# A change to a kernel

A Trainium2 kernel in raw Bass. Each change is traced through the code before it is run; then its result is given, and at the end why.

## The inputs

From the reference program:

~~~python
kernel_name = 'mk_prb_d2_jaxref_r8_09b2d6'
~~~

The reference program's inputs, by name, type and shape:

~~~text
L0_attn_x: float32 [8, 512, 128]
L0_attn_norm_w: float32 [128]
L0_attn_Wq: float32 [128, 128]
L0_attn_Wk: float32 [128, 128]
L0_attn_Wv: float32 [128, 128]
L0_attn_Wqf: float32 [8, 16]
L0_attn_Wkf: float32 [8, 16]
L0_attn_Wout: float32 [256, 128]
L0_ffn_w1_w: float32 [512, 128]
L0_ffn_w1_s: float32 [512]
L0_ffn_w2_w: float32 [512, 128]
L0_ffn_w2_s: float32 [512]
L0_ffn_h1_w: float32 [512, 512]
L0_ffn_h1_s: float32 [512]
L0_ffn_h2_w: float32 [512, 512]
L0_ffn_h2_s: float32 [512]
L0_ffn_w3_w: float32 [128, 512]
L0_ffn_w3_s: float32 [128]
L1_attn_Wq: float32 [128, 128]
L1_attn_bq: float32 [128]
L1_attn_Wk: float32 [128, 128]
L1_attn_bk: float32 [128]
L1_attn_Wv: float32 [128, 128]
L1_attn_bv: float32 [128]
L1_attn_Wo: float32 [128, 128]
L1_attn_bo: float32 [128]
L1_attn_ln_gamma: float32 [128]
L1_attn_ln_beta: float32 [128]
L1_ffn_Wg: float32 [8, 128]
L1_ffn_W1: float32 [8, 128, 512]
L1_ffn_b1: float32 [8, 512]
L1_ffn_W2: float32 [8, 512, 128]
L1_ffn_b2: float32 [8, 128]
~~~

## The kernel

This version passes the check below. Parts that the changes do not touch are left out, as marked.

~~~python
from contextlib import ExitStack
import math
import concourse.bass as bass
from concourse import mybir
F32 = mybir.dt.float32
F32R = mybir.dt.float32r
BF16 = mybir.dt.bfloat16
I32 = mybir.dt.int32
U32 = mybir.dt.uint32
ALU = mybir.AluOpType
ACT = mybir.ActivationFunctionType
AX_X = mybir.AxisListType.X
P = 128
NB, T = 8, 512
FIRST, LAST = 0, NB - 1
NT = T // P
H, D = 16, 8
G, HG = 4, 4
ROWS = 32
FC = 4
E = 8
WIN = 64
WQ = P + WIN
LIN, CAUSAL, SLIDE = range(3)
# ... lines 25 to 27 left out
SCALE = float(D) ** -0.5
TRI_AT = {0: 0, 1: 512, 3: 896, 2: 1024}
TRI_N = {j: T - P * j for j in range(NT)}
PROBS = 1280
SLIDE_AT = {j: WQ * j for j in range(NT)}
# ... lines 33 to 40 stand in the diff
STRIDE = NB * T + P
TILES = NB * T // P + E - 1
AFTER = E * STRIDE
REGION = AFTER + P * E
NOWHERE = 1 << 16
XB, OB, WB = 8, 4, 4
def tri_units(tag):
    return [f"{tag}{u}" for p in range(H // 2) for u in (f"{2 * p}a", f"{2 * p}b", f"{2 * p + 1}a", f"{2 * p + 1}b", f"_{p}")]
def slide_units(tag):
    return [f"{tag}{h}{u}" for h in range(H) for u in "ab"]
GROUP = 10
# ... lines 52 to 58 stand in the diff
    return BEHIND + min(len(SMAX_UNITS) - BEHIND, 5 * (n + 1) // 6)
LIN_WEIGH, LIN_TURN = {16: 0, 26: 1, 36: 2}, {23: 0, 33: 1}
CAUSAL_WEIGH, CAUSAL_TURN = {16: 0, 26: 1, 36: 2}, {23: 0, 33: 1}
SLIDE_WEIGH, SLIDE_TURN = {12: 0, 20: 1, 30: 2}, {17: 0, 25: 1}
def linear_order(before):
    def linear(m):
# ... lines 65 to 74 stand in the diff
            m += 1
    for n in range(BEHIND):
        units += [SMAX_UNITS[n]] + linear(m)
# ... lines 78 to 80 left out
def causal_order(before):
    units, s = [], BEHIND
# ... lines 83 to 94 left out
    units = []
# ... lines 96 to 107 left out
def dense_order(this, after):
    units = ["h1_0"] if after else []
# ... lines 110 to 113 left out
    units += [f"cols{SLIDE}"] if this else []
    units += ["h2_0"] if after else []
    units += ["mixed_first"] if this else []
# ... lines 117 to 122 stand in the diff
    for n in range(PAIRS):
        units += [CMAX_UNITS[n]] + (["gatesT"] if n == 7 else [])
# ... lines 125 to 128 left out
PARTS = {"opening": (False, False, True), "first": (False, True, True), "steady": (True, True, True), "last": (True, True, False),
# ... lines 130 to 146 left out
SHAPES = {
# ... lines 148 to 157 left out
def build(nc, dram, out):
    with ExitStack() as ctx:
# ... lines 160 to 165 left out
        norm_w, gamma, beta, bq1, bk1 = (sb(n + "_s", [P, 1]) for n in ("norm_w", "gamma", "beta", "bq1", "bk1"))
        w1T, w2T = sb("w1T_s", [P, T]), sb("w2T_s", [P, T])
        h1T, h2T, w3T = sb("h1T_s", [P, FC, T]), sb("h2T_s", [P, FC, T]), sb("w3T_s", [P, FC, P])
        s1, s2, sh1, sh2 = (sb(n + "_s", [P, FC]) for n in ("s1", "s2", "sh1", "sh2"))
        bv1, bo1 = (sb(n + "_s", [P, P]) for n in ("bv1", "bo1"))
        wq1, wk1, wv1, wo1 = (sb(n + "_s", [P, P]) for n in ("wq1", "wk1", "wv1", "wo1"))
# ... lines 172 to 179 left out
        x_in, xa, xs, xn, hrow = (sb(n, [P, NT, P]) for n in ("x_in", "xa", "xs", "xn", "hrow"))
        xnT, hT = sb("xnT_s", [P, T]), sb("hT_s", [P, T])
        bn, mv, pw, rs = sb("bn", [P, NT, 6]), sb("mv", [P, NT, 2]), sb("pw", [P, 2, NT]), sb("rs", [P, 2, NT])
        Q2, K2b = sb("Q2", [P, G, T], F32R), sb("K2", [P, H, T], F32R)
# ... lines 184 to 205 left out
            Q1, QM, K1 = sb("Q1", [P, G, T], F32R, early), sb("QM", [P, G, T], F32R, early), sb("K1", [P, H, T], F32R, early)
        W1, W2 = sb("W1_s", [P, E, T]), sb("W2_s", [P, E, FC, P])
        w_in, w_out = sb("w_in", [P, WB, T]), sb("w_out", [P, WB, T])
        hidden_a, hidden_b = ([probs[:, n + c // 2, LOW + T * (c % 2):LOW + T * (c % 2 + 1)] for c in range(FC)] for n in (0, 2))
        hidden_c = [probs[:, 2 + c // 3, T * (c % 3):T * (c % 3 + 1)] for c in range(FC)]
        spare = sb("spare", [P, T // 2])
        masked = [x.bitcast(BF16)[:, T * n:T * (n + 1)]
# ... lines 213 to 217 left out
        tile_xT = late[:, XB * ROW + OB * P:XB * ROW + (OB + 2) * P].rearrange("p (n c) -> p n c", c=P)
        tile_b1 = late[:, XB * ROW + (OB + 2) * P:XB * ROW + (OB + 2) * P + WB * FC].rearrange("p (n c) -> p n c", c=FC)
# ... lines 220 to 230 stand in the diff
            "cleared": 0, "slots_set": 0, "keys1_cleared": 0, "keys2_cleared": 0, "setup_pe": 0, "setup_dve": 0, "setup_done": 0,
            "x_loaded": 16, "stored": 16, "xa_ready": 1, "y_init": 1,
# ... lines 233 to 244 stand in the diff
        for n in range(XB):
            counts[f"tile_loaded{n}"] = 0
# ... lines 247 to 250 left out
        S = {name: ctx.enter_context(nc.semaphore(name)) for name in counts}
        def due(name, sequence, count):
            (b, ahead), each = sequence, counts[name]
            return b * each + (ahead * each + count)
        def in_bank(run, unit):
            part, b = run
# ... lines 257 to 262 left out
        def full_sem(run, unit):
            return S[f"full{PLACE[run[0]][unit][0]}"]
        def taken_sem(run, unit):
            return S[f"taken{PLACE[run[0]][unit][0]}"]
        def full_at(run, unit):
            return in_bank(run, unit) + 1
        def taken_at(run, unit):
            return in_bank(run, unit) + 1
        def bank_of(run, unit):
            return bank[PLACE[run[0]][unit][0]]
# ... lines 273 to 281 left out
        x_v = dram["x"].rearrange("b (t p) d -> b p t d", p=P)
        out_v = out.rearrange("b (t p) d -> b p t d", p=P)
# ... lines 284 to 289 stand in the diff
            setup_loads = [(wqfT, dram["wqfT"]), (wkfT, dram["wkfT"]), (wqT, dram["wqT"]), (blocks, dram["blocks"]), (ident[:, :], dram["ident"])]
            for dst, src in setup_loads:
                sp.dma_start(dst, src).then_inc(S["setup_weights"], 16)
            first_loads = [(wq[:, :], dram["wq"]), (wk[:, :], dram["wk"]), (wv[:, :], dram["wv"]), (norm_w[:, :], dram["norm_w"]),
                           (w1T[:, :], dram["w1T"]), (w2T[:, :], dram["w2T"]), (s1[:, :], dram["s1"]), (s2[:, :], dram["s2"]),
                           (causal_f, dram["causal_neg"]), (slide_f, dram["slide_neg"])]
            for dst, src in first_loads:
# ... lines 297 to 309 stand in the diff
                for s in slots:
# ... lines 311 to 317 stand in the diff
                else:
                    sp.dma_start(to[:, :, :].bitcast(F32), scratch[name].rearrange("(g i) r t -> (i r) g t", i=HG)).then_inc(S[f"slots_{name}"], 16)
# ... lines 320 to 328 stand in the diff
            def place_max(run, unit, mrow, to, sem):
                sp.wait_ge(taken_sem(run, unit), taken_at(run, unit))
                for i in range(HG):
                    row = ROWS * i + 3 * D
                    sp.dma_start(to[row:row + 1, :, :].rearrange("p g (n t) -> p (g n) t", t=P).bitcast(F32),
                                 mrow[G * NT * i:G * NT * (i + 1), :].bitcast(F32)).then_inc(S[sem], 16)
            def store(run, result_of):
                sp.wait_ge(taken_sem(run, "mixed_causal"), taken_at(run, "mixed_causal"))
                sp.sem_inc(S["unread"], 1)
                sp.dma_start(out_v[result_of], y[:, :, :]).then_inc(S["stored"], 16)
            def load_x(after_norm_of, which):
                sp.wait_ge(S["xa_ready"], due("xa_ready", after_norm_of, 1))
                sp.sem_inc(S["unread"], 1)
                sp.wait_ge(S["xn1"], due("xn1", after_norm_of, 1))
                sp.sem_inc(S["unread"], 1)
                sp.wait_ge(S["hrow1"], due("hrow1", after_norm_of, 1))
                sp.sem_inc(S["unread"], 1)
                sp.dma_start(x_in[:, :, :], x_v[which]).then_inc(S["x_loaded"], 16)
            def body(run, before, this, after):
                part, b = run
# ... lines 349 to 352 left out
                if after:
                    for name in ("q1", "k1", "qm1"):
                        split_and_send(run, (b, 1), name)
# ... lines 356 to 359 left out
                if after:
                    if this:
                        sp.wait_ge(taken_sem(run, SLIDE_UNITS[-1]), taken_at(run, SLIDE_UNITS[-1]))
# ... lines 363 to 381 stand in the diff
                place_max(("tail", NB), "causal_max", mrow_c, Q2, "placed_c")
                store(("tail", NB), LAST)
            def load_experts():
                sp.wait_ge(S["heads_out2"], due("heads_out2", (LAST, 0), G))
                sp.dma_start(W1[:, :, :], dram["W1"].rearrange("e p n -> p e n")).then_inc(S["expert_weights"], 16)
                sp.dma_start(W2[:, :, :, :].rearrange("p e c n -> p (e c) n"), dram["W2"].rearrange("e (c p) n -> p (e c) n", p=P))\
                    .then_inc(S["expert_weights"], 16)
            def load_tiles():
                sp.wait_ge(S["lists_ready"], 1)
                sp.wait_ge(S["rows_sent"], due("rows_sent", (LAST, 0), NT * K2 * 16))
                sp.wait_ge(S["pads_sent"], 16 * K2 * E)
                sp.wait_ge(S["after_sent"], 16 * K2 * E)
                for i in range(K2 * TILES):
                    if i >= XB:
                        sp.wait_ge(S[f"tile_added{(i - XB) % OB}"], 16 * ((i - XB) // OB + 1))
                    row = sp.value_load(list_r[0:1, i:i + 1], min_val=0, max_val=K2 * REGION - P)
                    sp.dma_start(tile_rows[:, i % XB, :], sorted_rows[bass.ds(row, P), :]).then_inc(S[f"tile_loaded{i % XB}"], 16)
# ... lines 399 to 414 left out
        def _(pe):
            def to_bank(run, unit):
                free = in_bank(run, unit)
                if not isinstance(free, int) or free > 0:
                    pe.wait_ge(taken_sem(run, unit), free)
                return bank_of(run, unit)
            def wait_taken(run, unit):
                pe.wait_ge(taken_sem(run, unit), taken_at(run, unit))
            def turn(run, unit, tile, rows=P):
                to = to_bank(run, unit)
                for t in range(NT):
                    mm = pe.transpose(to[0:rows, t * P:(t + 1) * P], tile(t), ident[:, :])
# ... lines 427 to 429 left out
            def project_rows(run, unit, x, w, n=P):
                to = to_bank(run, unit)
                for t in range(NT):
                    mm = pe.matmul(to[:, t * n:(t + 1) * n], x[:, t * P:(t + 1) * P], w, start=True, stop=True)
                mm.then_inc(full_sem(run, unit), 1)
            def dense(run, unit, w, src, c, parts=range(FC)):
                to = bank_of(run, unit) if parts[0] else to_bank(run, unit)
                for k in parts:
                    mm = pe.matmul(to[:, :], w[:, k, c * P:(c + 1) * P], src[k], start=(k == 0), stop=(k == FC - 1))
                if parts[-1] == FC - 1:
                    mm.then_inc(full_sem(run, unit), 1)
            def scores_into(run, unit, parts):
                to = to_bank(run, unit)
                for at, left, right in parts:
                    mm = pe.matmul(to[:, at:at + right.shape[1]], left, right, start=True, stop=True, skip_group_check=True)
# ... lines 445 to 447 left out
            def slide_max(run, n):
                h, parts = n // 2, []
                for j in (2 * (n % 2), 2 * (n % 2) + 1):
                    first = 0 if j == 0 else P * j - WIN
                    parts.append((WQ * (j % 2), q_part(Q1, h, P * j, P), K1[:, h, first:P * (j + 1)]))
                scores_into(run, SMAX_UNITS[n], parts)
            def causal_max(run, n):
                def part(h, j, at):
# ... lines 456 to 463 left out
            def tri_scores(run, units, keys, buf, n):
                def part(h, j, at):
# ... lines 466 to 478 left out
            def weigh(sequence, kind, g, other=None):
# ... lines 480 to 483 left out
                else:
                    pe.wait_ge(S[f"masked{kind}"], due(f"masked{kind}", sequence, 2 * g + 2))
                if g:
                    pe.wait_ge(S[f"heads_copied{kind}"], due(f"heads_copied{kind}", sequence, g))
                elif other:
                    pe.wait_ge(S[f"heads_copied{other[0]}"], due(f"heads_copied{other[0]}", other[1], G))
                starts, widths, head = (SLIDE_AT, SLIDE_N, NT * WQ) if kind == SLIDE else (TRI_AT, TRI_N, PROBS)
                for j in range(NT):
                    for i in range(HG):
                        at = head * (i % 2) + starts[j]
                        mm = pe.matmul(heads[ROWS * i:ROWS * i + D + 1, P * j:P * j + widths[j]],
                                       V[:, j, HG * g + i, :], slot_of(kind, 2 * g + i // 2)[:, at:at + widths[j]],
                                       start=(j == 0), stop=(j == NT - 1), skip_group_check=True)
                mm.then_inc(S[f"heads_out{kind}"], 1)
            def turn_heads(run, sequence, kind, g):
                pe.wait_ge(S[f"heads_copied{kind}"], due(f"heads_copied{kind}", sequence, g + 1))
                turn(run, f"rows{kind}_{g}", lambda t: ot[:, g % 2, t * P:(t + 1) * P])
            def turn_attn(run, kind):
                wait_taken(run, f"rows{kind}_{G - 1}")
                turn(run, f"cols{kind}", lambda t: attn[:, t, :])
            def turn_max(run, unit, mx, last):
                wait_taken(run, last)
                pe.transpose(to_bank(run, unit)[:, 0:P], mx[:, :], ident[:, :]).then_inc(full_sem(run, unit), 1)
            def mix_causal(run):
                wait_taken(run, f"cols{CAUSAL}")
                to = to_bank(run, "mixed_causal")
                for t in range(NT):
                    o = to[:, t * P:(t + 1) * P]
                    pe.matmul(o, gatesT[:, t * P:(t + 1) * P], b2[:, :], start=True, stop=False)
                    mm = pe.matmul(o, attnT[:, CAUSAL, t * P:(t + 1) * P], wo1[:, :], start=False, stop=True)
                mm.then_inc(full_sem(run, "mixed_causal"), 1)
            def mix_first(run):
                for kind in (LIN, SLIDE):
                    wait_taken(run, f"cols{kind}")
                to = to_bank(run, "mixed_first")
                for t in range(NT):
# ... lines 520 to 532 stand in the diff
                width = (NT + 1) * K2 * E
                pe.matmul(to[:, 0:width], before_p[:, :], picks[:, :, :].rearrange("p t n -> p (t n)"), start=True, stop=False, skip_group_check=True)
                for t in range(NT):
                    at = (t + 1) * K2 * E
                    mm = pe.matmul(to[:, at:width].rearrange("p (t n) -> p t n", n=K2 * E), ones[:, :],
                                   picks[:, t, :].unsqueeze(1).to_broadcast([P, NT - t, K2 * E]), start=False, stop=t == NT - 1, skip_group_check=True)
                mm.then_inc(full_sem(run, "prefix"), 1)
# ... lines 540 to 542 left out
            def linear_stage(run, before):
                _, b = run
                now, previous = (b, 0), (b, -1)
                def linear(m):
                    tri_scores(run, LIN_UNITS, K1, QM, m)
                    if m in LIN_WEIGH:
                        weigh(now, LIN, LIN_WEIGH[m], (SLIDE, previous) if before else None)
                    if m in LIN_TURN:
                        turn_heads(run, now, LIN, LIN_TURN[m])
                pe.wait_ge(S["slots_k1"], due("slots_k1", now, PLACED))
                pe.wait_ge(S["slots_qm1"], due("slots_qm1", now, 16))
                for m in range(LEAD):
# ... lines 555 to 573 stand in the diff
                        linear(m)
                        m += 1
                pe.wait_ge(S["slots_q1"], due("slots_q1", now, 16))
                for n in range(BEHIND):
                    slide_max(run, n)
                    linear(m)
# ... lines 580 to 582 left out
            def causal_stage(run, before):
                _, b = run
                now, previous = (b, 0), (b, -1)
                if before:
                    pe.wait_ge(S["placed_c"], due("placed_c", previous, PLACED))
# ... lines 588 to 646 left out
            def dense_stage(run, this, after):
# ... lines 648 to 680 left out
                if this:
# ... lines 682 to 686 left out
                    project(run, "k2", wk1[:, :], hT[:, :])
                    project(run, "q2", wq1[:, :], hT[:, :])
                    if after:
                        dense(run, "h2_2", h2T, hidden_b, 2, range(3, FC))
                    pe.wait_ge(S["xn2"], due("xn2", now, 1))
                    turn(run, "xnT2", lambda t: xn[:, t, :])
# ... lines 693 to 703 stand in the diff
                        turn_gates(run, previous)
                turn_max(run, "causal_max", mx_c, CMAX_UNITS[-1])
                pe.wait_ge(S["placed_c"], due("placed_c", previous, PLACED))
                for n in range(PAIRS):
                    tri_scores(run, CAUSAL_UNITS, K2b, Q2, n)
# ... lines 709 to 720 left out
            def tile_in(i):
# ... lines 722 to 725 left out
                for c in range(FC):
                    mm = pe.matmul(tile_hidden_bank(i)[:, c * P:(c + 1) * P], w_in[:, i % WB, c * P:(c + 1) * P], tile_xT[:, i % 2, :], start=True, stop=True)
                mm.then_inc(S["tile_hidden_full"], 1)
            def tile_back(i):
# ... lines 730 to 732 left out
                for c in range(FC):
                    mm = pe.matmul(tile_out_bank(i), tile_hidden[i % 2][:, c * P:(c + 1) * P], w_out[:, i % WB, c * P:(c + 1) * P],
                                   start=c == 0, stop=c == FC - 1)
                mm.then_inc(S["tile_out_full"], 1)
# ... lines 737 to 776 left out
        def _(act):
            def evacuate(run, unit, to, func, scale=1.0, bias=0.0):
                act.wait_ge(full_sem(run, unit), full_at(run, unit))
                return act.activation(to, bank_of(run, unit)[:, :], func, scale=scale, bias=bias)
            def split_hi(run, sequence, name, bias=0.0):
                evacuate(run, name, parts_of[name][0], ACT.Identity, bias=bias).then_inc(S[f"hi_{name}"], 1)
            def probs_from(run, unit, to, func, scale, bias, n=512):
                act.wait_ge(full_sem(run, unit), full_at(run, unit))
# ... lines 785 to 787 left out
                return act.activation(to, bank, func, scale=scale, bias=bias).then_inc(taken_sem(run, unit), 1)
            def pair_slot(sequence, kind, p, other=None):
                if p >= SLOTS:
                    act.wait_ge(S[f"heads_out{kind}"], due(f"heads_out{kind}", sequence, (p - SLOTS) // 2 + 1))
# ... lines 792 to 794 left out
            def tri_unit(run, units, slot, n, func, scale, bias):
                half, u = n % 5 // 2, n % 5
                if u == 4:
                    to = slot.rearrange("p (h n) -> p h n", h=2)[:, :, 1024:PROBS]
                else:
                    to = slot[:, PROBS * half + 512 * (u % 2):PROBS * half + 512 * (u % 2 + 1)]
# ... lines 801 to 804 left out
            def gelu(run, unit, to, scale):
                evacuate(run, unit, to, ACT.Gelu, scale=scale).then_inc(taken_sem(run, unit), 1)
            def linear_stage(run, before):
                now = (run[1], 0)
                for n in range(PAIRS):
                    p = n // 5
                    if n == 10:
# ... lines 812 to 819 stand in the diff
                        act.activation(table[:, :], half_neg[:, 0:1], ACT.Exp)
                copy_heads(now, 2)
            def causal_stage(run, before):
# ... lines 823 to 835 left out
            def slide_stage(run, before, this, after):
# ... lines 837 to 839 left out
                for n in range(len(SLIDE_UNITS)):
# ... lines 841 to 845 left out
                    if n == 4 and after:
                        evacuate(run, "hT1", hT[:, :], ACT.Identity, scale=norm_w[:, 0:1]).then_inc(taken_sem(run, "hT1"), 1)
# ... lines 848 to 852 left out
                    if n == 14 and after:
                        for c in range(FC):
                            evacuate(run, f"gate{c}", hidden_a[c], ACT.Silu, scale=s1[:, c:c + 1]).then_inc(taken_sem(run, f"gate{c}"), 1)
            def dense_stage(run, this, after):
                part, b = run
                now = (b, 0)
                if after:
                    if not this:
                        act.wait_ge(S["later_weights"], 16 * LATER_LOADS)
                    for c in range(FC):
                        gelu(run, f"h1_{c}", hidden_b[c], sh1[:, c:c + 1])
                    if this:
                        act.wait_ge(S["heads_out2"], due("heads_out2", now, G))
                    for c in range(2):
                        gelu(run, f"h2_{c}", hidden_c[c], sh2[:, c:c + 1])
                if this:
# ... lines 869 to 876 stand in the diff
                    last = act.activation(tile_hidden[i % 2][:, c * P:(c + 1) * P], tile_hidden_bank(i)[:, c * P:(c + 1) * P], ACT.Gelu,
                                          bias=tile_b1[:, i % WB, c:c + 1])
                last.then_inc(S["tile_gelu"], 1)
# ... lines 880 to 883 left out
                act.activation(tile_out[:, i % OB, :], tile_out_bank(i), ACT.Identity, scale=tile_rows[:, i % XB, P:P + 1]).then_inc(S["tile_weighed"], 1)
            later_loads = [(sh1[:, :], dram["sh1"]), (h1T[:, :, :], dram["h1T"].rearrange("(c p) n -> p c n", p=P)),
# ... lines 886 to 898 stand in the diff
            dense_stage(("opening", -1), False, True)
            linear_stage(("first", FIRST), False)
            causal_stage(("first", FIRST), False)
            slide_stage(("first", FIRST), *PARTS["first"])
            dense_stage(("first", FIRST), True, True)
            with act.Fori(1, LAST) as b:
# ... lines 905 to 919 left out
        def _(pool):
            def mask_tri(run, sequence, kind, units, p):
                pair = slot_of(kind, p).rearrange("p (h n) -> p h n", h=2)
                last_unit = units[5 * p + 4]
                pool.wait_ge(taken_sem(run, last_unit), taken_at(run, last_unit))
                pool.sem_inc(S["unread"], 1)
# ... lines 926 to 930 left out
                pool.affine_select(out=last, in_=last, compare_op=ALU.is_ge, fill=0.0, base=0,
                                   pattern=[[0, 2], [1, P]], channel_multiplier=-1).then_inc(S[f"masked{kind}"], 1)
            def mask_slide(run, p):
                last_unit = SLIDE_UNITS[4 * p + 3]
                pool.wait_ge(taken_sem(run, last_unit), taken_at(run, last_unit))
                pool.sem_inc(S["unread"], 1)
                tiles = slot_of(SLIDE, p)[:, 0:2 * NT * WQ].rearrange("p (n c) -> p n c", c=WQ)
# ... lines 938 to 948 left out
                pool.tensor_tensor(xa[:, :, :], x_in[:, :, :], xn[:, :, :], ALU.add).then_inc(S["xa_ready"], 1)
            def fill_rows(now):
                pool.wait_ge(S["xn2"], due("xn2", now, 1))
                pool.sem_inc(S["unread"], 1)
                if now[0] is not FIRST:
                    pool.wait_ge(S["rows_sent"], due("rows_sent", now, 0))
                pool.sem_inc(S["unread"], 1)
# ... lines 956 to 958 left out
                pool.sem_inc(S["unread"], 1)
                pool.tensor_scalar(token[:, :], token[:, :], float(T), None, ALU.add).then_inc(S["token_laps"], 1)
# ... lines 961 to 964 left out
                    pool.sem_inc(S["unread"], 1)
                    pool.wait_ge(S["placed"], due("placed", now, 1))
                    pool.sem_inc(S["unread"], 1)
# ... lines 968 to 1003 left out
                pool.sem_inc(S["unread"], 1)
                if before:
                    pool.wait_ge(S["stored"], due("stored", now, 0))
                pool.sem_inc(S["unread"], 1)
# ... lines 1008 to 1037 left out
            pool.memset(K1[:, H // 2:H, :].bitcast(F32), 0.0).then_inc(S["keys1_cleared"], 1)
# ... lines 1039 to 1041 left out
            pool.memset(causal_neg[:, 0:T - P], 0.0)
            pool.memset(half_neg[:, :], -0.5).then_inc(S["cleared"], 1)
            pool.wait_ge(S["setup_done"], 1)
            power((0, 0), 1)
            add_input((0, 0))
            pool.memset(K2b[:, :, :].bitcast(F32), 0.0).then_inc(S["keys2_cleared"], 1)
# ... lines 1048 to 1053 stand in the diff
                body(("steady", b), *PARTS["steady"])
            body(("last", LAST), *PARTS["last"])
            for n in range(NT * K2):
                send_row((LAST, 0), n)
            send_pads()
            for p in range(H // 2):
                mask_tri(("tail", NB), (LAST, 0), CAUSAL, CAUSAL_UNITS, p)
# ... lines 1061 to 1063 left out
        def _(dve):
# ... lines 1065 to 1067 left out
            def stats(sequence, nth, src, eps_inner):
# ... lines 1069 to 1071 left out
                dve.sem_inc(S["unread"], 1)
# ... lines 1073 to 1090 left out
            def split_lo(run, sequence, name, bias=None):
                high, low = parts_of[name]
# ... lines 1093 to 1101 left out
            def row_max(run, unit, mx, heads_and_tiles):
                dve.wait_ge(full_sem(run, unit), full_at(run, unit))
                dve.sem_inc(S["unread"], 1)
                beside = masked[PLACE[run[0]][unit][0]]
                for h, j, at, mask in heads_and_tiles:
                    n = mask.shape[1]
                    to = (h % HG) * G * NT + (h // HG) * NT + j
# ... lines 1109 to 1118 left out
            def causal_max(run, n):
                def part(h, j, at):
# ... lines 1121 to 1134 left out
            def divide_rows(run, sequence, kind, g):
# ... lines 1136 to 1143 left out
                to = attn[:, :, HG * D * g:HG * D * (g + 1)].rearrange("p t (i d) -> p t i d", d=D)
# ... lines 1145 to 1149 left out
                dve.sem_inc(S["unread"], 1)
# ... lines 1151 to 1170 left out
            def place_rows(run, now):
                wide = by_expert(place[:, :, :])
                dve.wait_ge(full_sem(run, "prefix"), full_at(run, "prefix"))
                prefix = bank_of(run, "prefix")[:, 0:(NT + 1) * K2 * E].rearrange("p (t n) -> p t n", t=NT + 1)
                lap("choice_laps", now, 6, dve.tensor_tensor(place[:, :, :], prefix[:, 0:NT, :], base[:, :].unsqueeze(1).to_broadcast([P, NT, K2 * E]), ALU.add))
                dve.tensor_tensor(base[:, :], prefix[:, NT, :], base[:, :], ALU.add).then_inc(taken_sem(run, "prefix"), 1)
                lap("choice_laps", now, 7, dve.tensor_tensor(place[:, :, :], place[:, :, :], picks[:, 0:NT, :], ALU.mult))
                dve.wait_ge(S["rows_filled"], due("rows_filled", now, 2))
                dve.sem_inc(S["unread"], 1)
# ... lines 1180 to 1185 left out
                dve.sem_inc(S["unread"], 1)
# ... lines 1187 to 1191 left out
                dve.sem_inc(S["unread"], 1)
# ... lines 1193 to 1195 left out
                dve.wait_ge(taken_sem(run, "prefix"), taken_at(run, "prefix"))
                dve.tensor_scalar(pad_i[:, :], base[:, :], lane[:, 0:1], None, ALU.add).then_inc(S["pads_counted"], 1)
            def list_tiles():
# ... lines 1199 to 1208 left out
                n_rows, steps, tile_no, more, tiles, befores, starts, ends, jumps, done, expert, row = views
# ... lines 1210 to 1234 left out
                dve.sem_inc(S["lists_ready"], 1)
            def stage_tile(i):
                if i == 0:
                    dve.wait_ge(S["expert_weights"], 16 * EXPERT_LOADS)
# ... lines 1239 to 1248 left out
            def add_mixed(run, sequence):
                dve.wait_ge(S["y_init"], due("y_init", sequence, 1))
                dve.sem_inc(S["unread"], 1)
                dve.wait_ge(full_sem(run, "mixed_causal"), full_at(run, "mixed_causal"))
                dve.tensor_tensor(y[:, :, :], bank_of(run, "mixed_causal")[:, :].rearrange("p (t n) -> p t n", n=P), y[:, :, :], ALU.add)\
                    .then_inc(taken_sem(run, "mixed_causal"), 1)
            def gate(run, c):
                dve.wait_ge(taken_sem(run, f"gate{c}"), taken_at(run, f"gate{c}"))
# ... lines 1257 to 1262 stand in the diff
                _, b = run
# ... lines 1264 to 1283 stand in the diff
                    if n == 1:
                        divide_rows(run, now, LIN, 1)
# ... lines 1286 to 1456 left out
def kernel(**inputs):
# ... lines 1458 to 1461 left out
    dram = {name: nc.dram_tensor(f"in_{name}", shape, F32, kind="ExternalInput").ap() for name, shape in SHAPES.items()}
# ... lines 1463 to 1466 left out
~~~

## The check

Each version is built for the chip and then run in the instruction-level simulator with its race detector on. The run must end, and the outputs must be finite and agree with the reference within bounds. A version can fail by a data race, a semaphore race, a deadlock, NaN or inf, wrong values, a read of memory that it has not written, or a refusal by the build. The simulator fills memory that was never written with NaN and refuses most reads of bytes that still belong to an earlier tile.

## Change 1, to the kernel above

~~~diff
--- before.py
+++ after.py
@@ -33,8 +33,8 @@
 SLIDE_N = {j: min(WQ, T - P * j) for j in range(NT)}
 SLOTS = 4
 LOW = 2 * NT * WQ
-SENT, PLACED = 3 * 16, HG * 16
-SETUP_LOADS, FIRST_LOADS, LATER_LOADS, EXPERT_LOADS = 5, 10, 21, 2
+SENT, PLACED, SET = 3 * 16, HG * 16, 3 * HG * 16
+SETUP_LOADS, FIRST_LOADS, LATER_LOADS, EXPERT_LOADS = 5, 10, 27, 2
 ROUTING = 6
 K2 = 2
 ROW = P + 2
@@ -52,7 +52,7 @@
 PAIRS = G * GROUP
 LIN_UNITS, CMAX_UNITS, CAUSAL_UNITS = tri_units("lin"), tri_units("cmax"), tri_units("causal")
 SMAX_UNITS, SLIDE_UNITS = slide_units("smax"), slide_units("slide")
-LEAD, BEHIND = 12, 8
+LEAD, BEHIND = 4, 8
 def linear_by(n):
     return LEAD + (n + 1) * (PAIRS - LEAD - BEHIND) // PAIRS
 def smax_by(n):
@@ -65,10 +65,11 @@
         return [LIN_UNITS[m]] + ([f"rows{LIN}_{LIN_TURN[m]}"] if m in LIN_TURN else [])
     units = []
     for m in range(LEAD):
-        units += linear(m) + (["prefix"] if m == 3 and before else []) + (["h2_3"] if m == 5 else []) + (["third_layer"] if m == 9 else [])
+        units += linear(m) + (["prefix"] if m == 3 and before else [])
     m = LEAD
     for n in range(PAIRS):
         units += [CMAX_UNITS[n]] if before else []
+        units += ["third_layer"] if n == 0 else []
         units += ["gatesT"] if n == 7 and before else []
         while m < linear_by(n):
             units += linear(m)
@@ -117,6 +118,7 @@
     units += ["h2_1"] if after else []
     units += ["h2_2"] if after else []
     units += ["hT2", "k2", "q2", "xnT2", "v2", "logits"] if this else []
+    units += ["h2_3"] if after else []
     return units
 def tail_order():
     units = ["prefix"]
@@ -220,11 +222,11 @@
         tile_hidden = [h2T[:, n, :] for n in range(2)]
         wqT, blocks, bdm = (probs[:, 0, P * n:P * (n + 1)] for n in range(3))
         causal_f, slide_f = x1[:, 0, :], x1[:, 1:3, :].rearrange("p a n -> p (a n)")[:, 0:WQ]
-        s3 = y[:, 0, :]
+        s3, wq1_in, wk1_in = (y[:, n, :] for n in range(3))
         wqfT, wkfT = (probs[0:16, 1, P * n:P * (n + 1)] for n in range(2))
         bank = [pb(f"bank{i}") for i in range(BANKS)]
         heads = pb("heads")
-        scratch = {n: nc.dram_tensor(f"slots_of_{n}", (H, ROWS, T), F32, kind="Internal").ap() for n in ("q1", "k1", "qm1", "q2", "k2")}
+        scratch = {n: nc.dram_tensor(f"slots_of_{n}", (H, ROWS, T), F32, kind="Internal").ap() for n in ("q1", "k1", "qm1")}
         sorted_rows = nc.dram_tensor("sorted_rows", (K2 * REGION, ROW), F32, kind="Internal").ap()
         counts = {
             "unread": 0, "setup_weights": 0, "first_weights": 0, "masks_ready": 0, "later_weights": 0, "expert_weights": 0, "w3_scaled": 0,
@@ -233,12 +235,12 @@
             "stats1": 1, "stats2": 1, "powered1": 2, "powered2": 2, "xn1": 1, "xn2": 1, "hrow1": 1, "hrow2": 1, "norm1_laps": 2, "norm2_laps": 2,
             "divided0": 2 * G, "divided1": G, "divided2": G, "choice_laps": 13,
             "hi_q1": 1, "hi_k1": 1, "hi_qm1": 1, "hi_q2": 1, "hi_k2": 1,
-            "sent_q1": SENT, "sent_k1": SENT, "sent_qm1": SENT, "sent_q2": SENT, "sent_k2": SENT,
-            "slots_q1": 16, "slots_k1": PLACED, "slots_qm1": 16, "slots_q2": 16, "slots_k2": PLACED, "placed_c": PLACED, "placed_s": PLACED,
+            "sent_q1": SENT, "sent_k1": SENT, "sent_qm1": SENT, "rows_zeroed": PLACED,
+            "slots_q1": 16, "slots_k1": PLACED, "slots_qm1": 16, "slots_q2": SET, "slots_k2": SET, "placed_c": PLACED, "placed_s": PLACED,
             "masked0": H // 2, "masked1": H // 2, "masked2": H // 2, "slide_edge": H // 2, "slide_middle": H // 2,
             "heads_out0": G, "heads_out1": G, "heads_out2": G, "heads_copied0": G, "heads_copied1": G, "heads_copied2": G,
             "x1_ready": 1, "shifted": 1, "exped": 1, "gated": 1, "picked": 1, "placed": 1, "rows_filled": 2, "gates_filled": 1,
-            "token_laps": 1, "third_added": 1, "rows_sent": NT * K2 * 16,
+            "token_laps": 1, "hidden_ready": 1, "third_added": 1, "rows_sent": NT * K2 * 16,
             "routing_set": 0, "after_sent": 0, "pads_sent": 0, "pads_counted": 0, "list_laps": 0, "lists_ready": 0,
             "tile_staged": 0, "tile_turned": 0, "tile_xT_ready": 0, "tile_hidden_full": 0, "tile_gelu": 0, "tile_out_full": 0, "tile_weighed": 0,
         }
@@ -284,6 +286,13 @@
         parts_of = {"q1": (Q2[:, 0, :], Q2[:, 1, :]), "qm1": (Q2[:, 2, :], Q2[:, 3, :]), "k1": (QM[:, 0, :], QM[:, 1, :]),
                     "q2": (Q1[:, 0, :], Q1[:, 1, :]), "k2": (Q1[:, 2, :], Q1[:, 3, :])}
         slots_to = {"q1": Q1, "qm1": QM, "k1": K1, "q2": Q2, "k2": K2b}
+        def set_slots(queue, name, part, slots):
+            to = Q2[:, :, :] if name == "q2" else K2b[:, :, :]
+            for s in slots:
+                for i in range(HG):
+                    row = ROWS * i + D * s
+                    groups = slice(0, G) if name == "q2" else slice(i, H, HG)
+                    queue.dma_start(to[row:row + D, groups, :].bitcast(F32), part[ROWS * i:ROWS * (i + 1), :].bitcast(F32)).then_inc(S[f"slots_{name}"], 16)
         @block.sync
         def _(sp):
             sp.dma_start(x_in[:, :, :], x_v[0]).then_inc(S["x_loaded"], 16)
@@ -297,13 +306,13 @@
                 sp.dma_start(dst, src).then_inc(S["first_weights"], 16)
             assert (len(setup_loads), len(first_loads)) == (SETUP_LOADS, FIRST_LOADS)
             for name in scratch:
-                sp.dma_start(scratch[name][:, 3 * D:4 * D, :], dram["slot_k" if name in ("k1", "k2") else "slot_q"]).then_inc(S["slots_set"], 16)
+                sp.dma_start(scratch[name][:, 3 * D:4 * D, :], dram["slot_k" if name == "k1" else "slot_q"]).then_inc(S["slots_set"], 16)
             sp.wait_ge(S["slots_set"], 16 * len(scratch))
             def set_keys(name, cleared, parts):
                 sp.wait_ge(S[cleared], parts)
                 for i in range(HG):
                     row = ROWS * i + 3 * D
-                    sp.dma_start(slots_to[name][row:row + D, i:H:HG, :].bitcast(F32), scratch[name].rearrange("(g i) r t -> i r g t", i=HG)[i][3 * D:4 * D])\
+                    sp.dma_start(slots_to[name][row:row + D, i:H:HG, :].bitcast(F32), scratch["k1"].rearrange("(g i) r t -> i r g t", i=HG)[i][3 * D:4 * D])\
                         .then_inc(S["slots_set"], 16)
             def send(name, part, slots):
                 view = scratch[name].rearrange("h (s d) t -> s h d t", d=D)
@@ -311,7 +320,7 @@
                     sp.dma_start(view[s], part.bitcast(F32)).then_inc(S[f"sent_{name}"], 16)
             def fetch(name):
                 to = slots_to[name]
-                if name in ("k1", "k2"):
+                if name == "k1":
                     groups = scratch[name].rearrange("(g i) r t -> i r g t", i=HG)
                     for i in range(HG):
                         sp.dma_start(to[ROWS * i:ROWS * i + 3 * D, i:H:HG, :].bitcast(F32), groups[i][0:3 * D]).then_inc(S[f"slots_{name}"], 16)
@@ -320,9 +329,9 @@
             def split_and_send(run, sequence, name):
                 halves = parts_of[name]
                 sp.wait_ge(S[f"hi_{name}"], due(f"hi_{name}", sequence, 1))
-                send(name, halves[0], (0, 2) if name in ("k1", "k2") else (0, 1))
+                send(name, halves[0], (0, 2) if name == "k1" else (0, 1))
                 sp.wait_ge(taken_sem(run, name), taken_at(run, name))
-                send(name, halves[1], (1,) if name in ("k1", "k2") else (2,))
+                send(name, halves[1], (1,) if name == "k1" else (2,))
             def fetch_sent(sequence, name):
                 sp.wait_ge(S[f"sent_{name}"], due(f"sent_{name}", sequence, SENT))
                 fetch(name)
@@ -363,19 +372,27 @@
                     fetch_sent((b, 1), "k1")
                     fetch_sent((b, 1), "qm1")
                 if this:
-                    split_and_send(run, (b, 0), "k2")
-                    split_and_send(run, (b, 0), "q2")
                     if before:
                         sp.wait_ge(S["heads_out1"], due("heads_out1", (b, -1), G))
                         sp.sem_inc(S["unread"], 1)
-                    fetch_sent((b, 0), "k2")
                     if after:
                         sp.wait_ge(S["sent_q1"], due("sent_q1", (b, 1), SENT))
                         sp.sem_inc(S["unread"], 1)
-                    fetch_sent((b, 0), "q2")
+                    for i in range(HG):
+                        row = ROWS * i + 3 * D
+                        sp.dma_start(Q2[row:row + D, :, :].bitcast(F32), scratch["q1"][0:G, 3 * D:4 * D, :].rearrange("g r t -> r g t")).then_inc(S["rows_zeroed"], 16)
+                    high, low = parts_of["k2"]
+                    sp.wait_ge(S["hi_k2"], due("hi_k2", (b, 0), 1))
+                    sp.sem_inc(S["unread"], 1)
+                    set_slots(sp, "k2", high, (0, 2))
+                    sp.wait_ge(taken_sem(run, "k2"), taken_at(run, "k2"))
+                    sp.sem_inc(S["unread"], 1)
+                    set_slots(sp, "k2", low, (1,))
                 if after:
                     if this:
-                        sp.wait_ge(S["slots_q2"], due("slots_q2", (b, 0), 16))
+                        sp.wait_ge(S["slots_k2"], due("slots_k2", (b, 0), SET))
+                        sp.sem_inc(S["unread"], 1)
+                        sp.wait_ge(S["slots_q2"], due("slots_q2", (b, 0), SET))
                         sp.sem_inc(S["unread"], 1)
                     fetch_sent((b, 1), "q1")
             def tail():
@@ -520,13 +537,15 @@
                     for n, kind in enumerate((LIN, SLIDE)):
                         mm = pe.matmul(to[:, t * P:(t + 1) * P], attnT[:, kind, t * P:(t + 1) * P], wout[:, n, :], start=(n == 0), stop=(n == 1))
                 mm.then_inc(full_sem(run, "mixed_first"), 1)
-            def third_layer(run):
-                wait_taken(run, f"h2_{FC - 1}")
-                to = to_bank(run, "third_layer")
-                for t in range(NT):
+            def third_layer(run, tiles):
+                if tiles[0] == 0:
+                    pe.wait_ge(S["hidden_ready"], due("hidden_ready", (run[1], 0), 1))
+                to = bank_of(run, "third_layer") if tiles[0] else to_bank(run, "third_layer")
+                for t in tiles:
                     for k in range(FC):
                         mm = pe.matmul(to[:, t * P:(t + 1) * P], hidden_c[k][:, t * P:(t + 1) * P], w3T[:, k, :], start=(k == 0), stop=(k == FC - 1))
-                mm.then_inc(full_sem(run, "third_layer"), 1)
+                if tiles[-1] == NT - 1:
+                    mm.then_inc(full_sem(run, "third_layer"), 1)
             def prefix(run, now):
                 pe.wait_ge(S["picked"], due("picked", now, 1))
                 to = to_bank(run, "prefix")
@@ -555,19 +574,18 @@
                     linear(m)
                     if m == 3 and before:
                         prefix(run, previous)
-                    if m == 5:
-                        dense(run, "h2_3", h2T, hidden_b, 3)
-                    if m == 9:
-                        if not before:
-                            pe.wait_ge(S["w3_scaled"], 1)
-                        third_layer(run)
                 if before:
-                    pe.wait_ge(S["slots_k2"], due("slots_k2", previous, PLACED))
-                    pe.wait_ge(S["slots_q2"], due("slots_q2", previous, 16))
+                    pe.wait_ge(S["rows_zeroed"], due("rows_zeroed", previous, PLACED))
+                    pe.wait_ge(S["slots_k2"], due("slots_k2", previous, SET))
+                    pe.wait_ge(S["slots_q2"], due("slots_q2", previous, SET))
+                else:
+                    pe.wait_ge(S["w3_scaled"], 3)
                 m = LEAD
                 for n in range(PAIRS):
                     if before:
                         causal_max(run, n)
+                    if n in (0, 1):
+                        third_layer(run, (2 * n, 2 * n + 1))
                     if n == 7 and before:
                         turn_gates(run, previous)
                     while m < linear_by(n):
@@ -693,11 +711,14 @@
                     project_rows(run, "v2", hT, wv1[:, :])
                     wait_taken(run, "xnT2")
                     project_rows(run, "logits", xnT, wgT[:, :], E)
+                if after:
+                    dense(run, "h2_3", h2T, hidden_b, 3)
             def tail_stage(run):
                 previous = (LAST, 0)
                 prefix(run, previous)
-                pe.wait_ge(S["slots_k2"], due("slots_k2", previous, PLACED))
-                pe.wait_ge(S["slots_q2"], due("slots_q2", previous, 16))
+                pe.wait_ge(S["rows_zeroed"], due("rows_zeroed", previous, PLACED))
+                pe.wait_ge(S["slots_k2"], due("slots_k2", previous, SET))
+                pe.wait_ge(S["slots_q2"], due("slots_q2", previous, SET))
                 for n in range(PAIRS):
                     causal_max(run, n)
                     if n == 7:
@@ -812,8 +833,6 @@
                         act.wait_ge(S["third_added"], due("third_added", now, 1))
                     slot = pair_slot(now, LIN, p) if n % 5 == 0 else slot_of(LIN, p)
                     tri_unit(run, LIN_UNITS, slot, n, ACT.Square, 0.5, 1.0)
-                    if n == 5:
-                        gelu(run, "h2_3", hidden_c[3], sh2[:, 3:4])
                     if n in (18, 28):
                         copy_heads(now, n // 10 - 1)
                     if n == 32:
@@ -869,8 +888,25 @@
                     evacuate(run, "hT2", hT[:, :], ACT.Identity, scale=gamma[:, 0:1], bias=beta[:, 0:1]).then_inc(taken_sem(run, "hT2"), 1)
                     split_hi(run, now, "k2", bk1[:, 0:1])
                     split_hi(run, now, "q2", bq1[:, 0:1])
+                    if part != "first":
+                        act.wait_ge(S["heads_out1"], due("heads_out1", (b, -1), G))
+                        act.sem_inc(S["unread"], 1)
+                    if after:
+                        act.wait_ge(S["sent_q1"], due("sent_q1", (b, 1), SENT))
+                        act.sem_inc(S["unread"], 1)
+                        act.wait_ge(S["sent_qm1"], due("sent_qm1", (b, 1), SENT))
+                        act.sem_inc(S["unread"], 1)
+                    act.wait_ge(S["hi_q2"], due("hi_q2", now, 1))
+                    act.sem_inc(S["unread"], 1)
+                    set_slots(act, "q2", parts_of["q2"][0], (0, 1))
+                    act.wait_ge(taken_sem(run, "q2"), taken_at(run, "q2"))
+                    act.sem_inc(S["unread"], 1)
+                    set_slots(act, "q2", parts_of["q2"][1], (2,))
                 if after:
                     gelu(run, "h2_2", hidden_c[2], sh2[:, 2:3])
+                    gelu(run, "h2_3", hidden_c[3], sh2[:, 3:4])
+                    act.wait_ge(taken_sem(run, "h2_3"), taken_at(run, "h2_3"))
+                    act.sem_inc(S["hidden_ready"], 1)
             def tile_gelu(i):
                 act.wait_ge(S["tile_hidden_full"], i + 1)
                 for c in range(FC):
@@ -886,13 +922,17 @@
                            (sh2[:, :], dram["sh2"]), (h2T[:, :, :], dram["h2T"].rearrange("(c p) n -> p c n", p=P)),
                            (s3, dram["s3"].partition_broadcast(P)), (w3T[:, :, :], dram["w3T"].rearrange("(c p) n -> p c n", p=P)),
                            (wout[:, :, :], dram["wout"].rearrange("a p n -> p a n")), (gamma[:, :], dram["gamma"]), (beta[:, :], dram["beta"]),
-                           (wq1[:, :], dram["wq1"]), (wk1[:, :], dram["wk1"]), (wv1[:, :], dram["wv1"]), (bq1[:, :], dram["bq1"]), (bk1[:, :], dram["bk1"]),
+                           (wq1_in, dram["wq1"]), (wk1_in, dram["wk1"]), (wv1[:, :], dram["wv1"]),
                            (bv1[:, :], dram["bv1"].partition_broadcast(P)), (wgT[:, :], dram["wgT"]), (b1[:, :], dram["b1"]),
                            (bo1[:, :], dram["bo1"].partition_broadcast(P)), (earlier[:, :], dram["earlier"]), (b2[:, :], dram["b2"]),
                            (wo1[:, :], dram["wo1"])]
             for dst, src in later_loads:
                 act.dma_start(dst, src).then_inc(S["later_weights"], 16)
-            assert len(later_loads) == LATER_LOADS
+            for to, name in ((bq1, "bq1"), (bk1, "bk1")):
+                for i in range(HG):
+                    act.dma_start(to[ROWS * i:ROWS * (i + 1), :], dram[name].rearrange("(g i r) o -> i r g o", i=HG, r=D)[i], allow_slow_non_contiguous=True)\
+                        .then_inc(S["later_weights"], 16)
+            assert len(later_loads) + 2 * HG == LATER_LOADS
             act.wait_ge(S["setup_done"], 1)
             act.wait_ge(S["first_weights"], 16 * FIRST_LOADS)
             slide_stage(("opening", -1), False, False, True)
@@ -1048,6 +1088,9 @@
             set_routing()
             pool.wait_ge(S["later_weights"], 16 * LATER_LOADS)
             pool.tensor_tensor(w3T[:, :, :], w3T[:, :, :], s3.unsqueeze(1).to_broadcast([P, FC, P]), ALU.mult).then_inc(S["w3_scaled"], 1)
+            for to, given in ((wq1, wq1_in), (wk1, wk1_in)):
+                pool.tensor_copy(to[:, :].rearrange("p (i r g) -> p i r g", r=D, g=G), given.rearrange("p (g i r) -> p i r g", i=HG, r=D))\
+                    .then_inc(S["w3_scaled"], 1)
             pool.wait_ge(S["masks_ready"], 1)
             body(("first", FIRST), *PARTS["first"])
             with pool.Fori(1, LAST) as b:
@@ -1257,6 +1300,13 @@
                 dve.wait_ge(full_sem(run, f"up{c}"), full_at(run, f"up{c}"))
                 dve.scalar_tensor_tensor(out=hidden_a[c], in0=bank_of(run, f"up{c}")[:, :], scalar=s2[:, c:c + 1],
                                          in1=hidden_a[c], op0=ALU.mult, op1=ALU.mult).then_inc(taken_sem(run, f"up{c}"), 1)
+            def add_third(run, now):
+                dve.wait_ge(S["xa_ready"], due("xa_ready", now, 1))
+                dve.sem_inc(S["unread"], 1)
+                dve.wait_ge(full_sem(run, "third_layer"), full_at(run, "third_layer"))
+                dve.sem_inc(S["third_added"], 1)
+                dve.tensor_tensor(xs[:, :, :], bank_of(run, "third_layer")[:, :].rearrange("p (t n) -> p t n", n=P), xa[:, :, :], ALU.add)\
+                    .then_inc(taken_sem(run, "third_layer"), 1)
             def take_gates(run):
                 take(run, "gatesT", gatesT[:, :], lambda x: x[0:E, :])
             def linear_stage(run, before):
@@ -1264,20 +1314,16 @@
                 now, previous = (b, 0), (b, -1)
                 if before:
                     place_rows(run, previous)
-                dve.wait_ge(S["xa_ready"], due("xa_ready", now, 1))
-                dve.sem_inc(S["unread"], 1)
-                dve.wait_ge(full_sem(run, "third_layer"), full_at(run, "third_layer"))
-                dve.sem_inc(S["third_added"], 1)
-                dve.tensor_tensor(xs[:, :, :], bank_of(run, "third_layer")[:, :].rearrange("p (t n) -> p t n", n=P), xa[:, :, :], ALU.add)\
-                    .then_inc(taken_sem(run, "third_layer"), 1)
                 for n in range(PAIRS):
                     if before:
                         causal_max(run, n)
-                    if n == 1 and before:
+                    if n == 1:
+                        add_third(run, now)
+                    if n == 2 and before:
                         weigh_experts(previous)
                     if n == 7 and before:
                         take_gates(run)
-                    if n == 23:
+                    if n == 28:
                         divide_rows(run, now, LIN, 0)
                 for n in range(BEHIND):
                     slide_max(run, n)
~~~

### Trace

**1. Hunks in order.**
- Constants: `SET` = 192, `LATER_LOADS` = 27, `LEAD` = 4.
- Order lists: `third_layer` moves behind `cmax` unit 0, and `h2_3` moves to the end of the dense stage.
- `wq1_in`, `wk1_in` alias `y[:, 1]`, `y[:, 2]`. The DRAM scratch for q2 and k2 is dropped.
- Counts: `rows_zeroed`, `hidden_ready`, and new totals for `slots_q2` and `slots_k2`.
- `set_slots` copies parts of Q1 directly into Q2 or K2b.
- SP: slot setup, the copies for k2, the row fill of Q2, and the wait before fetching q1.
- PE: split `third_layer`, waits on `w3_scaled` 3, `rows_zeroed` and `SET`, and an earlier `h2_3`.
- ACT: copies for q2, `gelu` of `h2_3`, permuted bias loads. Pool: permuted weights.
- DVE: `add_third` at n == 1, `weigh_experts` at n == 2, `divide_rows` at n == 28.

**2. Counts.** The load list loses `bq1` and `bk1`: 21 - 2 = 19. Two biases over four groups add 8, giving 27. `set_slots` issues two high slots times 4, then one low slot times 4: 12 × 16 = 192 = `SET`, for each of q2 and k2. `rows_zeroed` gets 4 × 16 = 64 = `PLACED`. `w3_scaled` gets 1 + 2 = 3. These agree with their waits.

**3. Is the permutation right?** Weight column g*32 + i*8 + r goes to i*32 + r*4 + g. Projection partition 32i + 4r + g then holds head 4g + i, dimension r. `part[32*i:32*i+32]` flattens as (r, g), and the destination `to[row:row+8, groups, :]` flattens as (r, g, t). For K2b, `slice(i, H, HG)` selects heads i, 4+i, 8+i, 12+i. For i = 3, s = 2 the rows are 96+16 to 96+24. Biases take the same order. The values agree. The source is [32, 512] against [8, 4, 512]; both have 16384 elements, partitions stay in dim 0 on each side, and each destination element is named once.

**4. The last slot rows.** Q2 rows 32i+24 to 32i+31 come from `scratch["q1"][0:G, 3*D:4*D, :]`, filled once at setup. The q1 sends use s = 0, 1, 2 and touch only scratch rows 0 to 23. `place_max` writes row 32i+24 after the transposed maxima are taken, and PE produced those after waiting on `rows_zeroed`. This closes. K2b rows come from `set_keys`, behind `keys2_cleared`. Any further wait on `slots_set` is in left-out lines.

**5. Can Q2 be overwritten while q1 or qm1 parts still leave it?** ACT waits `sent_q1` and `sent_qm1`. SP waits `sent_q1`, and its earlier `fetch_sent((b, 1), "qm1")` waits for the other. Old causal reads are behind `heads_out1`. In part "first" there is no earlier block. Closed.

**6. Are the sources complete before the copies?** For q2, ACT waits `hi_q2`, then `taken` q2 from the DVE split. SP does the same for k2. Each completion semaphore is waited only at the full block total. The Trainium skill says only the full increment of a DMA means that its data has landed; the totals used here respect that.

**7. Third layer.** `h2_3` is computed at the end of dense. Its `gelu` writes `probs[:, 3, 0:512]`, after ACT's `heads_out2` wait when `this` holds. `hidden_ready` follows `taken` for `h2_3`. The opening stage gives 1, and block 0 needs 1. PE runs tiles 0, 1 at n = 0 and 2, 3 at n = 1, and DVE adds after `causal_max` 1. ACT waits `third_added` at linear unit 10, while PE has issued only units 0 to 4 by n = 1, so no cycle forms.

**8. The rescheduled linear turns.** `linear_by(28)` = 4 + 29*28//40 = 24, so m = 23 and its head turn run at n = 28, matching DVE's `n == 28`. `linear_by(39)` = 32. Unit 33 and the second turn fall at BEHIND n = 1, matching `divide_rows(run, now, LIN, 1)`. `prefix` at m = 3 stays inside `LEAD` = 4. Closed.

**9. Who else writes Q1 while it is a DMA source?** With `after`, SP waits `slots_k2` and `slots_q2` at `SET` before `fetch_sent((b, 1), "q1")`. That closes the first and steady parts. In the last part `after` is false, so SP leaves its body after issuing the low k2 copies. It waits neither for them nor for anything of q2.

**10. Is Q1's memory reused then?** `Q1`, `QM` and `K1` are allocated in `early`, at deeper indentation. `W1`, `W2`, `w_in`, `w_out` follow outside it. Per partition the first set is 4*512*4 = 8192 bytes, 8192, and 16*512*4 = 32768: 49152 in all. The second is 8*512*4 = 16384, 16384, 8192, 8192: also 49152. The equal totals and the stack form indicate that the second set lies over the first, with W1's 16384 bytes covering Q1 and QM.

**11. What guards the W1 load?** `load_experts` waits only `sp.wait_ge(S["heads_out2"], due("heads_out2", (LAST, 0), G))`. That event ends the slide reads of Q1. The dense stage afterwards uses Q1 again through `parts_of["q2"]` and `parts_of["k2"]`. Formerly SP passed `fetch_sent` for k2 and q2 first, so every send out of Q1 had landed. Those waits left with the removed block.

Now SP can pass `taken` of k2, issue the low copies, find `heads_out2` already met, and issue the W1 load. At that point ACT may not have written `Q1[:, 0, :]` for q2, and the k2 copies may still be reading. The Trainium skill's DMA page says two DMAs on the same queue are not ordered, so SP's issue order does not protect them.

**12. Does the call order save it?** The calls stand in left-out lines. If `load_experts()` ran after `tail()`, the `causal_max` wait in `place_max` would cover the hazard, because PE first waits `slots_k2` and `slots_q2`. The `heads_out2` wait would then be redundant. A dedicated gate on `heads_out2` suits a prefetch issued before `tail()`, where the old body made it safe. The point is probable, not proven.

**13. Other late accesses.** `load_tiles` needs `lists_ready`; if it follows `tail()`, `place_max` covers it. Pool's copies read the `y` aliases before its first body. The writer of `y` is in left-out lines.

**14. Weighing.** Arithmetic, counts, slots and the schedule close. The riskiest access is the W1 load over Q1 after the last block, whose protection was the removed pair of `fetch_sent` waits. With the likely call order, the race detector should report the W1 DMA against the q2/k2 parts before wrong values matter. The unseen call order is the main chance of a pass.

Verdict before the run: it fails with a data race (chance of passing: 39 in 100).

### Result

The version failed with a data race.

~~~text
RaceCondition: Single-core race (core 0)
WRITE(W1_s) without proper synchronization with prior op READ(Q1) which is DVE instruction #2874, but this WRITE is only synchronized with DVE instructions through #2873. The current op is SDMA packets on HWDGE queue of SP (qSPDynamicHW) engines 0,1,2,3,4,5,6,7,8,9,10,11,12,13,14,15 (#350 on engine 0).
Prior Instruction I-10159 : DVE TensorScalarPtr wait:S[hi_q2]>=8 out=[dt.float32r@Q1_set+512:[[2048, 128], [1, 512]]] in=[dt.float32@bank5_set:[[512, 128], [1, 512]], dt.float32@bq1_s_set:[[1, 128], [1, 1]], dt.float32@Q1_set:[[2048, 128], [1, 512]]] op0=AluOpType.add reverse0=False op1=AluOpType.subtract reverse1=False apply_transpose=False is_tensor_scalar_addr=False is_scalar_tensor_tensor=True is_tensor_tensor_scan=False negate_second_output=False  update:S[taken5]++1
Current Instruction I-337 :  SP DMACopy wait:S[heads_out2]>=32 out=[dt.float32@W1_s_set:[[4096, 128], [512, 8], [1, 512]]] in=[dt.float32@in_W1_set:[[512, 128], [65536, 8], [1, 512]]] queue=qSPDynamicHW mode=Copy oob_is_err=True cce_op=AluOpType.bypass single_packet=False ant_dge_precooked=True  update:S[expert_weights]+=16
~~~

## Trying a fix

Step 11 found this fault. The current instruction I-337 writes `W1_s` after `heads_out2` reaches 32, or G = 4 over NB = 8 blocks. The prior I-10159 is the q2 low split, DVE #2874, still reading `Q1`; the write is ordered only through #2873.

~~~diff
--- before.py
+++ after.py
@@ -400,4 +400,8 @@
                 store(("tail", NB), LAST)
             def load_experts():
+                sp.wait_ge(S["slots_k2"], due("slots_k2", (LAST, 0), SET))
+                sp.sem_inc(S["unread"], 1)
+                sp.wait_ge(S["slots_q2"], due("slots_q2", (LAST, 0), SET))
+                sp.sem_inc(S["unread"], 1)
                 sp.wait_ge(S["heads_out2"], due("heads_out2", (LAST, 0), G))
                 sp.dma_start(W1[:, :, :], dram["W1"].rearrange("e p n -> p e n")).then_inc(S["expert_weights"], 16)
~~~

Both totals include the low copies, issued only after `taken` of k2 and q2, so the split's reads and writes and all copies out of Q1 precede the W1 write. The last block's totals are 8 × 192 = 1536, which PE already awaits in `tail_stage`. Nothing printed that feeds these copies needs the expert weights, so a cycle is unlikely. The main risk is a second fault in the tail that the first one hid. Chance of passing: 77 in 100.

The patched version passed the check.

The run shows that the two waits cure the reported fault and that the check finds no other fault in the patched version; the patched version was not run on a chip. The copies for q2 stay on ACT. The patch gives up the overlap of the expert-weight loads with the last block's k2 and q2 copies. The added `sem_inc` lines on `unread` order nothing that the load needs.

## Why change 1 failed

A load may overwrite a buffer only after every use of it, and `heads_out2` counts the slide heads, not the uses of the k2 and q2 parts. The rule comes from the code and the message. Before the change SP itself waited on `sent_k2` and `sent_q2` in its two `fetch_sent` calls.

A chip could be harmed (not run): the Trainium skill's overview says that engines are independent and that unsynchronised access to the same memory is a real hazard.

The trace in hindsight. The verdict was right. Step 11 decided it, and step 9 supplied the missing SP wait in part "last".

Step 13 is too narrow in "The writer of `y` is in left-out lines". The printed `later_loads` write `wq1_in` and `wk1_in`, Pool waits `16 * LATER_LOADS` before it copies them, and `add_mixed` also writes `y`.

Step 10 inferred the overlap from equal totals of 49152 bytes, and step 12 guessed the call order. The message bears out both: W1 conflicts with Q1, and the wait in `place_max`, which would have ordered the split, had not come before the load. Step 11 is too broad in saying that two DMAs on one queue are not ordered: within one queue of one DMA engine, a later packet's write does come after an earlier packet's read. Its conclusion stands, because a DMA's packets may be spread over several engines and nothing orders them across engines. Step 11 named ACT's q2 write and the k2 copies, while the reported pair has the DVE split of q2. The unfinished k2 copies, likely a second race, are covered in the patched version by the `slots_k2` wait.

To carry over. When transfers move to another issuing engine, or a staging step is dropped, list every later instruction that relied on the waits removed with them. Do this above all for the last loop part and for buffers that overlay the transfer's source.
